# A change to a kernel

A Trainium2 kernel in raw Bass. Each change is traced through the code before it is run; then its result is given, and at the end why.

## The inputs

The reference program's inputs, by name, type and shape:

~~~text
x: float32 [2, 512, 128]
ctx_1024: float32 [2, 77, 128]
g_xattn: float32 [2]
g_ffn: float32 [2]
L0_xattn_w_sim: float32 [384]
L0_xattn_b_sim: float32 [1]
L0_xattn_W_qv: float32 [512, 128]
L0_xattn_b_qv: float32 [128]
L0_ffn_wg: float32 [128, 8]
L0_ffn_w1: float32 [8, 128, 512]
L0_ffn_b1: float32 [8, 512]
L0_ffn_w2: float32 [8, 512, 128]
L0_ffn_b2: float32 [8, 128]
L1_xattn_W_sq: float32 [128, 128]
L1_xattn_b_sq: float32 [128]
L1_xattn_W_sk: float32 [128, 128]
L1_xattn_b_sk: float32 [128]
L1_xattn_W_sv: float32 [128, 128]
L1_xattn_b_sv: float32 [128]
L1_xattn_W_so: float32 [128, 128]
L1_xattn_b_so: float32 [128]
L1_xattn_W_cq: float32 [128, 128]
L1_xattn_b_cq: float32 [128]
L1_xattn_W_ck: float32 [128, 128]
L1_xattn_b_ck: float32 [128]
L1_xattn_W_cv: float32 [128, 128]
L1_xattn_b_cv: float32 [128]
L1_xattn_W_co: float32 [128, 128]
L1_xattn_b_co: float32 [128]
L1_xattn_W_ff1: float32 [128, 512]
L1_xattn_b_ff1: float32 [512]
L1_xattn_W_ff2: float32 [512, 128]
L1_xattn_b_ff2: float32 [128]
L1_xattn_g_ln1: float32 [128]
L1_xattn_b_ln1: float32 [128]
L1_xattn_g_ln2: float32 [128]
L1_xattn_b_ln2: float32 [128]
L1_xattn_g_ln3: float32 [128]
L1_xattn_b_ln3: float32 [128]
L1_ffn_Wg: float32 [128, 24]
L1_ffn_W1: float32 [24, 128, 512]
L1_ffn_b1: float32 [24, 512]
L1_ffn_W2: float32 [24, 512, 128]
L1_ffn_b2: float32 [24, 128]
L1_ffn_ln_hid_w: float32 [4, 512]
L1_ffn_ln_hid_b: float32 [4, 512]
L1_ffn_ln_out_w: float32 [128]
L1_ffn_ln_out_b: float32 [128]
~~~

## The kernel

This version passes the check below. Parts that the changes do not touch are left out, as marked.

~~~python
from contextlib import ExitStack
import concourse.bass as bass
from concourse import mybir
F32 = mybir.dt.float32
BF16 = mybir.dt.bfloat16
U32 = mybir.dt.uint32
ALU = mybir.AluOpType
ACT = mybir.ActivationFunctionType
AX = mybir.AxisListType
P = 128
D = 128
B, SEQ = 2, 512
TB = SEQ // P
T = B * TB
N = B * SEQ
J = 77
NH, HD = 16, 8
HG = NH // 4
# ... lines 19 to 21 left out
E1, NG, C1 = 24, 4, 22
M1 = NG * C1
CG = E1 * C1
F1 = 512
# ... lines 26 to 30 left out
V_HW = V_B1 + E0 * F0 // P
V_HB = V_HW + NG * F1 // P
NV = V_HB + NG * F1 // P
(R_QV, R_SV, R_SO, R_CV, R_CO, R_FF2, R_LNW, R_LNB) = range(8)
(W_SQ, W_SK, W_SV, W_SO, W_CQ, W_CK, W_CV, W_CO) = range(8)
MU = 4 * TB
UNITS = B * HG
LEAD = 28
RING = (4, 5, 7)
KQ, KM = 72, 75
QUADS = E1 // 4
BLOCKS = 3
DVE_QUADS = (6, 8)
# ... lines 44 to 51 stand in the diff
    def step(self, ins):
        ins.then_inc(self.sem, 1)
        self.n += 1
        return self.n
    def wait(self, n=None):
        self.eng.wait_ge(self.sem, self.n if n is None else n)
    def link(self, ins):
        self.step(ins)
        self.wait()
def flamingo_kernel(nc, a, out):
    ctx = ExitStack()
    with ctx:
        def sb(name, shape, dt=F32):
            return ctx.enter_context(nc.sbuf_tensor(name, shape, dt))
        def sem(name):
            return ctx.enter_context(nc.semaphore(name))
        def sems(name, n):
            return [sem(f"{name}{i}") for i in range(n)]
        R0 = sb("R0", [P, 8192])
        w1_0 = R0[:, 0:4096].rearrange("p (e h) -> p e h", e=E0)
        w2_0 = R0[:, 4096:8192].rearrange("p (e m) -> p e m", e=E0 * 4)
        got1 = [R0[:, 2 * F1 * i:2 * F1 * (i + 1)].rearrange("p (k f) -> p k f", k=2) for i in range(4)]
# ... lines 74 to 76 left out
        slot1h = [R0[:, 5632 + CG // 2 * i:5632 + CG // 2 * (i + 1)].bitcast(BF16) for i in range(T)]
        R1 = sb("R1", [P, 24576])
        def r1(start, n, parts=P):
            return R1[0:parts, start:start + n]
# ... lines 81 to 94 left out
        slots0T = r1(11264, 2048)
        hid0 = [r1(13312 + 1024 * i, 1024).rearrange("p (f c) -> p f c", f=4) for i in range(2)]
        yrow0 = r1(15360, 2048).rearrange("p (a d) -> p a d", a=16)
        got0 = r1(17408, 2048).rearrange("p (t k d) -> p t k d", t=T, k=2)
        Q9 = r1(0, 8192).bitcast(BF16).rearrange("p (b h t) -> p b h t", b=B, h=NH)
        K9 = r1(8192, 8192).bitcast(BF16).rearrange("p (b h t) -> p b h t", b=B, h=NH)
        probs = [r1(16384 + 1024 * i, 1024) for i in range(4)]
        qparts = r1(20480, 1536).bitcast(BF16).rearrange("p (i t) -> p i t", i=3)
        kparts = r1(22016, 1536).bitcast(BF16).rearrange("p (i t) -> p i t", i=3)
        qmask = [r1(at, 512) for at in (16384, 16896, 23552, 24064)]
        krest = r1(19456, 512)
        qcT = r1(16384 + 2048, 1024)
        PT = [r1(8192 * b, 8192, J).rearrange("p (h t) -> p h t", h=NH) for b in range(B)]
        PC = 8 * J
        pc = [r1(16384 + PC * i, PC).rearrange("p (h j) -> p h j", h=8) for i in range(3)]
# ... lines 110 to 116 stand in the diff
        kbd = R3[:, :].rearrange("p (b h j) -> p b h j", b=B, h=NH)
        slots1T = R3[:, 0:E1 * M1 + 8]
        hid1T = [r1(4096 + E1 * M1 * f, E1 * M1 + 8) for f in range(3)] + [R3[:, 0:E1 * M1 + 8]]
        t1 = sb("t1", [P, T, D])
        t2 = sb("t2", [P, T, D])
        t3 = sb("t3", [P, T, D])
        xn = sb("xn", [P, T, D])
        xT = sb("xT", [P, N])
        attn = sb("attn", [P, T, D])
        attnT = sb("attnT", [P, N])
        flat = lambda tile: tile[:, :, :].rearrange("p t d -> p (t d)")
        x2, xres, xa = t1, t2, t3
        def top(tile):
            return tile.bitcast(BF16).rearrange("p (n two) -> p n two", two=2)[:, :, 1]
        sent_last = attnT[:, 0:512].bitcast(BF16).rearrange("p (t d) -> p t d", t=T)
        sent_rest = t3
# ... lines 133 to 139 stand in the diff
        ident = sb("ident", [P, P])
        ones_b = sb("ones_b", [P, P], BF16)
        before = sb("before", [P, P], BF16)
        rev = sb("rev", [P, E1])
        group_row = sb("group_row", [P, T])
        head_of = sb("head_of", [P, NH])
        early = [sb(f"early{i}", [P, E1 * 32]) for i in range(2)]
        zeros, mcol = early[0][:, 0:512], early[0][:, 512:512 + UNITS * MU].rearrange("p (u m) -> p u m", u=UNITS)
        cxT, imgT, rT, kcT = [early[1][:, B * J * i:B * J * (i + 1)] for i in range(4)]
        vrow, ones_f = early[0][0:NV, 640:768], early[1][:, 4 * B * J:4 * B * J + P]
# ... lines 150 to 152 left out
        wx_qk = sb("wx_qk", [P, 2, P])
        vcol = sb("vcol", [P, NV])
        bias = sb("bias", [P, 8, D])
# ... lines 156 to 165 left out
        vaug = sb("vaug", [P, T, NH, HD + 1])
# ... lines 167 to 181 left out
        rdl = sb("rdl", [P, T * E1])
        rkey = sb("rkey", [P, T * E1])
        rtmp = sb("rtmp", [P, T * E1])
        oh = [sb(f"oh{k}", [P, T * E1], BF16) for k in range(2)]
# ... lines 186 to 188 left out
        gate = [sb(f"gate{k}", [P, 2, T]) for k in range(2)]
        ring = [R2[:, 512 * i:512 * i + 512] for i in range(4)] + [ff1[:, :], ff2[:, :, :].rearrange("p k d -> p (k d)")]
        yblock = [[ring[2 * i][:, 0:4 * D], ring[2 * i + 1][:, 0:2 * D]] for i in range(BLOCKS)]
        HP = 3 * F1 // 2
        hpieces = [v[:, 0:HP] for v in (
            R0[:, 4096:4096 + HP], R0[:, 4096 + HP:4096 + 2 * HP], vaug[:, :, :, :].rearrange("p t h d -> p (t h d)"),
# ... lines 195 to 202 stand in the diff
        disp0_d = nc.dram_tensor("disp0_d", (E0 * C0, W0), F32).ap()
        y0_d = nc.dram_tensor("y0_d", (2 * N, D), F32).ap()
        q_d = nc.dram_tensor("q_d", (B, HG, 3, 3, 32, SEQ), BF16).ap()
        k_d = nc.dram_tensor("k_d", (B, HG, 3, 32, SEQ), BF16).ap()
        h1_d = nc.dram_tensor("h1_d", (BLOCKS * QUADS * P, F1), F32).ap()
        y1_d = nc.dram_tensor("y1_d", (BLOCKS * QUADS * P, D), F32).ap()
        pool_self, dve_self, act_self = sem("pool_self"), sem("dve_self"), sem("act_self")
        consts = sem("consts")
        ld_x, ld_cx, ld_vec, ld_gate = sem("ld_x"), sem("ld_cx"), sem("ld_vec"), sem("ld_gate")
        ld_wqv, ld_bias, ld_wx, ld_w0 = sem("ld_wqv"), sem("ld_bias"), sem("ld_wx"), sem("ld_w0")
        ld_ff, ld_hid, ld_W1, ld_W2 = sem("ld_ff"), sem("ld_hid"), sem("ld_W1"), sem("ld_W2")
# ... lines 214 to 223 left out
        w_tp, wT_ready, wsum_mm, hqT_ready, prodT_ready, w14_ready, hcq_mm, x1_ready = (
            sem("w_tp"), sem("wT_ready"), sem("wsum_mm"), sem("hqT_ready"), sem("prodT_ready"),
            sem("w14_ready"), sem("hcq_mm"), sem("x1_ready"))
        logits_mm, route_sub, route_exp, onehot, loc_mm, rows_ready, grow_ready = (
            sem("logits_mm"), sem("route_sub"), sem("route_exp"), sem("onehot"), sem("loc_mm"), sem("rows_ready"),
# ... lines 229 to 236 left out
        qk_mm, v_mm, qk_ready, q_parts, k_parts, v_ready = (
            sem("qk_mm"), sem("v_mm"), sem("qk_ready"), sem("q_parts"), sem("k_parts"), sem("v_ready"))
# ... lines 239 to 243 left out
        s2_mm, s2_exp, pv_mm, oT_ready, o_tp, o_norm = (
            sem("s2_mm"), sem("s2_exp"), sem("pv_mm"), sem("oT_ready"), sem("o_tp"), sem("o_norm"))
        attn_tp, attnT_ready, proj_mm, xa_ready = sem("attn_tp"), sem("attnT_ready"), sem("proj_mm"), sem("xa_ready")
        qc_mm, qc_ready, c_mm, c_sub, c_exp, c_tp, c_PT, c_pv = (
            sem("qc_mm"), sem("qc_ready"), sem("c_mm"), sem("c_sub"), sem("c_exp"), sem("c_tp"), sem("c_PT"), sem("c_pv"))
        ff_mm, ff_gelu, ff2_mm, x4_ready = sem("ff_mm"), sem("ff_gelu"), sem("ff2_mm"), sem("x4_ready")
        y_rest = sem("y_rest")
        y_parts, slot_onehot, disp_mm = sem("y_parts"), sem("slot_onehot"), sem("disp_mm")
# ... lines 252 to 263 stand in the diff
        act_quads = [i for i in range(BLOCKS * QUADS) if i not in DVE_QUADS]
        def wait_quad_copied(eng, i):
            if i in DVE_QUADS:
                eng.wait_ge(h1_dve, DVE_QUADS.index(i) + 1)
            else:
                eng.wait_ge(h1_act, act_quads.index(i) + 1)
        def wait_block_copied(eng, blk, part):
            eng.wait_ge(y1_act, 2 * blk + part + 1)
        def wait_block_stored(eng, blk):
            if blk < 2:
                eng.wait_ge(h1_wr[2 + blk], 16 * (QUADS // 2) + 32)
            else:
                eng.wait_ge(y1_wr, 32)
        def wait_half_stored(eng, blk, half):
            eng.wait_ge(h1_wr[2 * (blk % 2) + half], 16 * (QUADS // 2) * (blk // 2 + 1))
# ... lines 279 to 302 left out
        def _(sp):
# ... lines 304 to 307 left out
            sp.dma_start(gates[:, 0:2], row(a["g_xattn"]).to_broadcast([P, 2])).then_inc(ld_gate, 16)
            sp.dma_start(gates[:, 2:4], row(a["g_ffn"]).to_broadcast([P, 2])).then_inc(ld_gate, 16)
            sp.dma_start(bsim[:, :], row(a["L0_xattn_b_sim"])).then_inc(ld_gate, 16)
            sp.dma_start(wqv, a["L0_xattn_W_qv"].rearrange("(k p) n -> p k n", p=P)).then_inc(ld_wqv, 16)
            for r, name in enumerate(("L0_xattn_b_qv", "L1_xattn_b_sv", "L1_xattn_b_so", "L1_xattn_b_cv", "L1_xattn_b_co",
                                      "L1_xattn_b_ff2", "L1_ffn_ln_out_w", "L1_ffn_ln_out_b")):
                sp.dma_start(bias[:, r, :], row(a[name]).to_broadcast([P, D])).then_inc(ld_bias, 16)
            sp.dma_start(b2_0.rearrange("p e d -> p (e d)"),
                         row(a["L0_ffn_b2"].rearrange("e d -> (e d)")).to_broadcast([P, E0 * D])).then_inc(ld_bias, 16)
# ... lines 317 to 330 left out
            sp.dma_start(disp0_d.rearrange("(p a) d -> p a d", p=P),
                         empty.unsqueeze(1).to_broadcast([P, 16, W0])).then_inc(zeroed, 16)
# ... lines 333 to 336 left out
            sp.dma_start(y0_d.rearrange("(p a) d -> p (a d)", p=P).rearrange("p (a z) -> p a z", z=512),
                         zeros[:, 0:512].unsqueeze(1).to_broadcast([P, 4, 512])).then_inc(y0_zeroed, 16)
# ... lines 339 to 346 left out
            sp.dma_start(K9[KQ:KM, :, :, :].rearrange("p b h (u q) -> p (b h u) q", q=P),
                         ones_b[KQ:KM, :].unsqueeze(1).to_broadcast([3, NH * T, P])).then_inc(ld_ones, 16)
            def store_keys(b, hg):
                rows, cols = slice(32 * hg, 32 * hg + 32), slice(b * SEQ, (b + 1) * SEQ)
                sp.dma_start(k_d[b, hg].rearrange("i p t -> p i t"), kparts[rows, :, cols]).then_inc(part_wr[hg != 1], 16)
            def store_queries(b, hg):
                rows, cols = slice(32 * hg, 32 * hg + 32), slice(b * SEQ, (b + 1) * SEQ)
                for copy in range(3):
                    sp.dma_start(q_d[b, hg, :, copy].rearrange("i p t -> p i t"),
                                 qparts[rows, :, cols]).then_inc(part_wr[hg != 1], 16)
# ... lines 357 to 397 left out
            load_max(1)
            store_queries(1, 2)
            store_queries(1, 3)
            load_packed(1, 0)
            load_packed(1, 1)
# ... lines 403 to 416 stand in the diff
                if blk >= 2 and s % 3 == 0:
                    wait_half_stored(sp, blk - 2, s // 3)
                sp.dma_start(h1_d[P * i:P * (i + 1), :], ring[s]).then_inc(h1_wr[2 * (blk % 2) + s // 3], 16)
            for blk in range(BLOCKS):
                for part, (first, count) in enumerate(((0, 4), (4, 2))):
                    at = P * (QUADS * blk + first)
                    wait_block_copied(sp, blk, part)
                    sp.dma_start(y1_d[at:at + P * count, :].rearrange("(a p) d -> p a d", p=P),
                                 yblock[blk][part].rearrange("p (a d) -> p a d", a=count)).then_inc(
                                     h1_wr[2 + blk] if blk < 2 else y1_wr, 16)
# ... lines 427 to 431 left out
        def _(pool):
# ... lines 433 to 469 left out
            for b in range(B):
# ... lines 471 to 473 left out
                g.tensor_tensor(sent_last[:, half, :].rearrange("p t d -> p (t d)"), rest, top(rest),
                                ALU.subtract).then_inc(y_parts, 1)
# ... lines 476 to 494 left out
            def split(full, rest, parts, b):
                cols = slice(b * SEQ, (b + 1) * SEQ)
# ... lines 497 to 502 left out
            split(qf, qf[:, 0:SEQ], qparts, 0).then_inc(q_parts, 1)
            for u in range(UNITS):
# ... lines 505 to 508 left out
                g.tensor_tensor(mparts[:, u, 2, :], mneg[:, :], mparts[:, u, 1, :], ALU.subtract).then_inc(max_parts, 1)
                if u == 0:
                    pool.wait_ge(qk_ready, K_1)
                    split(kf, kf[:, SEQ:N], kparts, 1).then_inc(k_parts, 1)
                    pool.wait_ge(qk_ready, Q_1)
                    split(qf, qf[:, SEQ:N], qparts, 1).then_inc(q_parts, 1)
                    pool.wait_ge(qk_ready, V_1)
                    values1 = vaug[:, TB:T, :, 0:HD]
                    g.tensor_tensor(values1, values1, bias[:, R_SV, :].rearrange("p (h d) -> p h d", h=NH).unsqueeze(1).to_broadcast(
                        [P, TB, NH, HD]), ALU.add).then_inc(v_ready, 1)
                if u == 2:
                    pool.wait_ge(ln_out, 3 * T)
                    for t in range(T):
                        me.step(g.tensor_scalar(xres[:, t, :], x2[:, t, :], mv[:, t, 0:1], rstds[:, 0, t:t + 1],
                                                ALU.subtract, ALU.mult))
# ... lines 524 to 529 stand in the diff
                cleared = me.step(g.memset(weights[:, :], 0.0))
            me.wait(cleared)
            g.iota(slot_iota.rearrange("p (e c) -> p e c", c=C1), [[0, E1], [1, C1]], base=0, channel_multiplier=0, allow_small_or_imprecise_dtypes=True).then_inc(consts, 1)
            pool.wait_ge(grow_ready, 1)
            def last_rest(u):
                pool.wait_ge(hid_r1, u + 1)
                g.tensor_tensor(hlast[u % 6], hrest[u % 6], top(hrest[u % 6]), ALU.subtract).then_inc(hid_p3, 1)
            def last_weights():
                pool.wait_ge(slot_onehot, T * ONEHOT_EXPERTS + T)
                pool.wait_ge(comb_ready, 1)
                for b in range(B):
                    t = NG - 1 + TB * b
                    first = C1 * (NG - 1) - 32 * (BLOCKS - 1)
                    g.tensor_tensor(early[b][:, :].rearrange("p (e m) -> p e m", m=32)[:, :, first:first + C1],
                                    slot1h[t].rearrange("p (e c) -> p e c", c=C1),
                                    comb[:, t, :].unsqueeze(2).to_broadcast([P, E1, C1]), ALU.mult).then_inc(w_ready, 1)
            for q in range(T):
                gr, t = q // 2, paired[q]
                blk = min(gr, BLOCKS - 1)
# ... lines 549 to 552 left out
                if q % 2 == 0 and gr < BLOCKS:
                    for half in range(2):
                        wait_half_stored(pool, blk, half)
                if q >= 4:
                    pool.wait_ge(hvar, q - 3)
# ... lines 558 to 564 left out
            for q, t in enumerate(paired[:T - B]):
                blk = q // 2
                if q % 2 == 0:
                    wait_block_stored(pool, blk)
# ... lines 569 to 572 left out
        def _(act):
            s = nc.scalar
            def evac_xT(i, v, batches=range(B), at=None):
                for b in batches:
# ... lines 577 to 579 left out
                    if v is None:
                        s.copy(dst, src).then_inc(xT_ready, 1)
# ... lines 582 to 591 left out
            s.copy(wsim[:, :], ps[:, 2, B * J:B * J + 3]).then_inc(ctx_ready, 1)
# ... lines 593 to 595 left out
            s.activation(simrow[:, :], ps[0:1, 3, 0:B * J], ACT.Identity, bias=bsim[:, 0:1]).then_inc(ctx_ready, 1)
# ... lines 597 to 605 left out
            for b in range(B):
                act.wait_ge(w_tp, b + 1)
                s.copy(simT[:, b * SEQ:(b + 1) * SEQ], ps[0:J, 6 + b, :]).then_inc(wT_ready, 1)
            for b in range(B):
                act.wait_ge(wsum_mm, b + 1)
                s.copy(hqT[:, b * SEQ:(b + 1) * SEQ], bank(b)).then_inc(hqT_ready, 1)
# ... lines 612 to 617 left out
            for b in range(B):
                half = slice(b * TB, (b + 1) * TB)
                act.wait_ge(ln_out, T + TB * (b + 1))
                s.copy(sent[1][:, half, 0:D], sent[0][:, half, 0:D]).then_inc(sent_ready, 1)
            route_exps(0, E0)
            act.wait_ge(cx_tp, 3)
            s.copy(vcol[:, :], ps[:, 7, 0:NV]).then_inc(vcol_ready, 1)
            act.wait_ge(vcol_ready, 1)
            act.wait_ge(kc_mm, 1)
            s.activation(kcT[:, :], ps[:, 0, 0:B * J], ACT.Identity, bias=vcol[:, V_BCK:V_BCK + 1]).then_inc(kc_ready, 1)
            def evac_slots0(c):
                act.wait_ge(slots0_tp, c + 1)
                s.copy(slots0T[:, 512 * c:512 * c + 512], bank(c % 2)).then_inc(slots0T_ready, 1)
            evac_slots0(0)
            for e in range(E0):
# ... lines 633 to 640 left out
                for f in range(2):
                    ins = s.activation(hid0[e % 2][:, f, :], ps[:, 2 + 2 * (e % 2), f * C0:(f + 1) * C0], ACT.Relu,
                                       bias=vcol[:, V_B1 + 4 * e + f:V_B1 + 4 * e + f + 1])
# ... lines 644 to 649 left out
            def evac_projection(b, n):
                full, parts, vec, bk = ((kf, kparts, V_BSK, 3), (qf, qparts, V_BSQ, 2))[n]
                cols = slice(b * SEQ, (b + 1) * SEQ)
                act.wait_ge(qk_mm, 2 * b + n + 1)
                s.activation(full[:, cols], bank(bk), ACT.Identity, bias=vcol[:, vec:vec + 1])
                s.activation(parts[:, 0, cols], bank(bk), ACT.Identity, bias=vcol[:, vec:vec + 1]).then_inc(qk_ready, 1)
            def evac_masked(h):
                act.wait_ge(vc_ready, 2)
                act.wait_ge(qk_mm, 2)
# ... lines 659 to 673 left out
            s.copy(vaug[:, TB:T, :, 0:HD], bank(0).rearrange("p (t h d) -> p t h d", t=TB, h=NH)).then_inc(qk_ready, 1)
            def evac_oT(u, produced, count):
# ... lines 676 to 678 left out
                s.copy(oT[u % 2], bank(6)).then_inc(oT_ready, 1)
            for st in range(TB * UNITS + 1):
                for idx in (2 * st, 2 * st + 1):
                    if st < TB * UNITS:
                        act.wait_ge(s2_mm, idx + 1)
                        if idx >= 4:
                            act.wait_ge(pv_mm, (idx - 4) // 2 + 1)
# ... lines 686 to 693 left out
            def evac_attnT(i, b, at):
                act.wait_ge(attn_tp, 2 * i + b + 1)
                s.copy(attnT[:, b * SEQ:(b + 1) * SEQ], bank(at)).then_inc(attnT_ready, 1)
            def evac_qcT(b, at):
                act.wait_ge(qc_mm, b + 1)
                s.activation(qcT[:, b * SEQ:(b + 1) * SEQ], bank(at), ACT.Identity,
                             bias=vcol[:, V_BCQ:V_BCQ + 1]).then_inc(qc_ready, 1)
# ... lines 701 to 729 left out
            def gelu(b, f):
                act.wait_ge(ff_mm, 4 * b + f + 1)
                s.activation(geluT[:, f, b * SEQ:(b + 1) * SEQ], bank(4 * (1 - b) + f), ACT.Gelu,
                             bias=vcol[:, V_BFF1 + f:V_BFF1 + f + 1]).then_inc(ff_gelu, 1)
# ... lines 734 to 741 left out
            def half_of(tile, b):
                return tile[:, b * TB:(b + 1) * TB, :].rearrange("p t d -> p (t d)")
            def next_part1(i, b):
                act.wait_ge(y_rest, REST1[i, b])
                s.copy(half_of(yparts[:, i], b), bank(REST_BANK[i, b])).then_inc(y_parts, 1)
# ... lines 747 to 756 left out
            def evac_slots1(gr):
                act.wait_ge(disp_mm, B * (gr + 1))
                bk = 6 * (gr % 2)
                s.copy(slots1T[:, 0:E1 * M1].rearrange("p (a e m) -> p a e m", a=2, m=M1)[:, :, :, C1 * gr:C1 * (gr + 1)],
                       ps[:, bk:bk + 2, 0:CG // 2].rearrange("p a (e c) -> p a e c", c=C1)).then_inc(slots1T_ready, 1)
            def copy_quad(i):
                blk, slot = i // QUADS, i % QUADS
                act.wait_ge(h1_mm, i + 1)
                if blk >= 1:
                    wait_half_stored(act, blk - 1, slot // 3)
                s.copy(ring[slot], bank(W1_BANKS[i % 3])).then_inc(h1_act, 1)
            def hid_std(q):
                act.wait_ge(hvar, q + 1)
                s.activation(tmp8[:, q:q + 1], tmp8b[:, q:q + 1], ACT.Sqrt).then_inc(hstd, 1)
            def evac_hidden(c):
                gr, f = c // 4, c % 4
                act.wait_ge(hdisp_mm, c + 1)
                bk = chunk_bank(c)
                s.activation(hid1T[f][:, 0:E1 * M1].rearrange("p (a e m) -> p a e m", a=2, m=M1)[:, :, :, C1 * gr:C1 * (gr + 1)],
                             ps[:, bk:bk + 2, 0:CG // 2].rearrange("p a (e c) -> p a e c", c=C1), ACT.Relu,
                             bias=vcol[:, V_HB + c:V_HB + c + 1], scale=vcol[:, V_HW + c:V_HW + c + 1]).then_inc(hid1T_ready, 1)
            evac_slots1(0)
# ... lines 779 to 796 stand in the diff
            def copy_quads(first, last):
                for i in range(first, last + 1):
                    copy_quad(i)
            copy_quad(7)
            copy_quads(9, 10)
            hid_std(0)
            copy_quads(11, 13)
            hid_std(1)
            copy_quads(14, 17)
            evac_hidden(0)
            hid_std(2)
            evac_hidden(1)
# ... lines 809 to 830 stand in the diff
            for i, gr in enumerate(out_order):
                if i == 1:
                    copy_block(2, 0)
                    copy_block(2, 1)
                act.wait_ge(ln_stats, 12 + i + 1)
                s.activation(std[:, 0, gr::TB], var_eps[:, 0, gr::TB], ACT.Sqrt).then_inc(ln_std, 1)
        @block.vector
        def _(dve):
            me = Chain(dve, dve_self)
            v = nc.vector
            def stats(src, i, b, again=False):
                half = slice(b * TB, (b + 1) * TB)
                for t in range(b * TB, (b + 1) * TB):
                    me.step(v.bn_stats(st6[:, t, :], src[:, t, :]))
# ... lines 845 to 859 left out
            def scale_tile(src, dst, t, again=False):
                v.tensor_scalar(dst[:, t, 0:D], src[:, t, :], mv[:, t, 0:1], rstds[:, int(again), t:t + 1],
                                ALU.subtract, ALU.mult).then_inc(ln_out, 1)
# ... lines 863 to 874 left out
            for b in range(B):
# ... lines 876 to 880 left out
                v.tensor_tensor(simA[:, half, :], sim, mx[:, half].unsqueeze(2).to_broadcast([P, TB, J]),
                                ALU.subtract).then_inc(sim_sub, 1)
# ... lines 883 to 898 left out
            v.tensor_tensor(small[:, 8:16].rearrange("p (b t) -> p b t", b=B), mx.rearrange("p (b t) -> p b t", b=B),
                            ps[:, 4, 0:B].unsqueeze(2).to_broadcast([P, B, TB]), ALU.subtract).then_inc(batt_sub, 1)
# ... lines 901 to 916 left out
            for b in range(B):
                dve.wait_ge(hqT_ready, b + 1)
                half = slice(b * SEQ, (b + 1) * SEQ)
                v.tensor_tensor(prodT[:, half], hqT[:, half], xT[:, half], ALU.mult).then_inc(prodT_ready, 1)
# ... lines 921 to 947 left out
            def route(i, E, C, logits, loc_of):
# ... lines 949 to 954 left out
                dve.wait_ge(logits_mm, i + 1)
# ... lines 956 to 1023 left out
            for b in range(B):
                half = slice(b * TB, (b + 1) * TB)
                dve.wait_ge(ln_out, T + TB * (b + 1))
                v.tensor_tensor(sent_rest[:, half, :], sent[0][:, half, 0:D], sent[0][:, half, :].bitcast(BF16)[:, :, 1:2 * D:2],
                                ALU.subtract).then_inc(y_rest, 1)
# ... lines 1029 to 1039 left out
            for e in range(E0 + 1):
# ... lines 1041 to 1048 left out
                if e >= 1:
                    dve.wait_ge(y0_mm, e)
                    v.tensor_tensor(yrow0[:, 2 * e - 2:2 * e, :], ps[:, 6 + (e - 1) % 2, 0:2 * D].rearrange("p (a d) -> p a d", a=2),
                                    b2_0[:, e - 1:e, :].to_broadcast([P, 2, D]), ALU.add).then_inc(y0_row, 1)
# ... lines 1053 to 1071 left out
            def row_max(n):
# ... lines 1073 to 1075 left out
                v.tensor_reduce(mcol[:, u, col:col + 1], bank(ring_bank("row", n)), AX.X, ALU.max).then_inc(s1_max, 1)
# ... lines 1077 to 1101 left out
            for st in range(TB * UNITS + 1):
# ... lines 1103 to 1109 left out
                if st == ATTN0_STEP:
                    dve.wait_ge(attn_tp, 1)
                    v.tensor_copy(attnT[:, 0:SEQ], bank(ring_bank("attn", 0))).then_inc(attnT_ready, 1)
# ... lines 1113 to 1119 left out
            for un in range(2 * T):
# ... lines 1121 to 1131 left out
                v.tensor_tensor(pc[un % 3].rearrange("p (b h) j -> p b h j", b=2), sc,
                                m.unsqueeze(3).to_broadcast([P, 2, 4, J]), ALU.subtract).then_inc(c_sub, 1)
# ... lines 1134 to 1149 left out
            v.tensor_scalar(neg_ident, ident[:, :], -1.0, None, ALU.mult).then_inc(y_rest, 1)
            x4 = t3
            for b in range(B):
# ... lines 1153 to 1159 left out
                scale_of(x4, xn, 5, b)
            def half_of(tile, b):
                return tile[:, b * TB:(b + 1) * TB, :].rearrange("p t d -> p (t d)")
            route(1, E1, C1, ps[:, 2, 0:T * E1].rearrange("p (t e) -> p t e", e=E1),
                  lambda k: ps[:, 3 + k, 0:T * E1].rearrange("p (t e) -> p t e", e=E1))
            ohe = [oh[k][:, :].rearrange("p (t e) -> p t e", e=E1) for k in range(2)]
            g1 = gate[1]
            me.step(v.tensor_tensor(comb[:, :, :], ohe[0], g1[:, 0, :].unsqueeze(2).to_broadcast([P, T, E1]), ALU.mult))
            kk = rkey[:, :].rearrange("p (t e) -> p t e", e=E1)
            me.link(v.tensor_tensor(kk, ohe[1], g1[:, 1, :].unsqueeze(2).to_broadcast([P, T, E1]), ALU.mult))
            v.tensor_tensor(comb[:, :, :], comb[:, :, :], kk, ALU.add).then_inc(comb_ready, 1)
            lnw = bias[:, R_LNW, :]
            me.step(v.tensor_scalar(lnw, lnw, tg[:, 3:4], None, ALU.mult))
# ... lines 1173 to 1182 stand in the diff
                wait_half_stored(dve, blk - 1, slot // 3)
# ... lines 1184 to 1199 stand in the diff
                me.link(v.bn_aggr(mv[:, q, :], st6[:, q, :]))
                v.tensor_scalar(tmp8b[:, q:q + 1], mv[:, q, 1:2], MOE_EPS, None, ALU.add).then_inc(hvar, 1)
                dve.wait_ge(hstd, q + 1)
                me.link(v.reciprocal(rstd[:, q:q + 1], tmp8[:, q:q + 1]))
                me.link(v.tensor_scalar(inner, inner, mv[:, q, 0:1], rstd[:, q:q + 1], ALU.subtract, ALU.mult))
                v.tensor_tensor(rest, inner, top(inner), ALU.subtract).then_inc(hid_r1, 1)
            c = 4 * NG - 1
            tail = hid1T[3][:, 0:E1 * M1].rearrange("p (a e m) -> p a e m", a=2, m=M1)[:, :, :, C1 * (NG - 1):M1]
            dve.wait_ge(hdisp_mm, c + 1)
            me.link(v.tensor_scalar(tail, ps[:, chunk_bank(c):chunk_bank(c) + 2, 0:CG // 2].rearrange("p a (e c) -> p a e c", c=C1),
                                    vcol[:, V_HW + c:V_HW + c + 1], vcol[:, V_HB + c:V_HB + c + 1], ALU.mult, ALU.add))
            v.tensor_scalar(tail, tail, 0.0, None, ALU.max).then_inc(hid1T_dve, 1)
            for i, gr in enumerate(out_order):
                pair = [gr + TB * b for b in range(B)]
                if gr == NG - 1:
# ... lines 1215 to 1237 left out
        def _(pe):
            m = nc.tensor
            def tp(dst, src, k):
                return m.transpose(dst, src, ident[0:k, 0:k])
            def spin(columns, at=1):
                m.matmul(ps[:, at, 0:columns], ones_b[:, :], zeros[:, 0:columns // 2].bitcast(BF16), start=True, stop=True)
            def transpose_tiles(src, ready, first, done, batches=range(B), at=None):
                for b in batches:
                    for s in range(TB):
                        if ready is not None:
                            pe.wait_ge(ready, first + b * TB + s + 1)
# ... lines 1249 to 1260 left out
            tp(ps[:, 2, B * J:B * J + 3], wsim_row[:, :], 3).then_inc(cx_tp, 1)
# ... lines 1262 to 1279 left out
            def weight_transposes(b):
# ... lines 1281 to 1283 left out
                ins.then_inc(w_tp, 1)
            spins(4)
            pe.wait_ge(simmax, B)
            tp(ps[0:T, 0, 0:P], small[:, 0:T], P).then_inc(mrow_tp, 1)
            spins(3)
            pe.wait_ge(mrow_max, 1)
            tp(ps[0:1, 1, 0:T], small[0:T, 46:47], T).then_inc(mrow_tp, 1)
# ... lines 1291 to 1302 left out
            for b in range(B):
                pe.wait_ge(wT_ready, b + 1)
                m.matmul(bank(b), cx[:, b, :], simT[:, b * SEQ:(b + 1) * SEQ], start=True, stop=True).then_inc(wsum_mm, 1)
# ... lines 1306 to 1323 left out
            ins.then_inc(logits_mm, 1)
# ... lines 1325 to 1342 left out
            tp(ps[:, 7, V_BSQ:V_BSK + 1], vrow_qk[:, :], 2).then_inc(cx_tp, 1)
# ... lines 1344 to 1354 left out
            def one_hot_dispatch(c):
# ... lines 1356 to 1359 left out
                for part in range(3):
# ... lines 1361 to 1364 left out
                    for t in range(T):
                        if part == 0:
                            pe.wait_ge(slot_onehot, 2 * (T * c + t + 1))
                        rows = (top(sent[0][:, t, 0:D]), top(sent_rest[:, t, :]), sent_last[:, t, :])[part]
# ... lines 1369 to 1406 left out
            def project_heads(b, n):
# ... lines 1408 to 1410 left out
                m.matmul(bank(3 - n), wx_qk[:, 1 - n, :], xT[:, b * SEQ:(b + 1) * SEQ], start=True, stop=True).then_inc(qk_mm, 1)
# ... lines 1412 to 1439 left out
            def max_transpose(u):
                pe.wait_ge(s1_max, MU * (u + 1))
                ring_free("max", u)
                tp(ps[0:MU, ring_bank("max", u), 0:P], mcol[:, u, :], P).then_inc(max_tp, 1)
# ... lines 1444 to 1454 left out
            def values(st):
# ... lines 1456 to 1466 left out
                ins.then_inc(pv_mm, 1)
# ... lines 1468 to 1539 left out
            pe.wait_ge(s1_max, MU * UNITS)
            def cross_queries(b, at):
                pe.wait_ge(xT_ready, 6 + b + 1)
                m.matmul(bank(at), wx[:, W_CQ, :], xT[:, b * SEQ:(b + 1) * SEQ], start=True, stop=True).then_inc(qc_mm, 1)
# ... lines 1544 to 1641 left out
            gate_products(1).then_inc(logits_mm, 1)
# ... lines 1643 to 1663 left out
            def dispatch(gr):
                if gr >= 2:
                    pe.wait_ge(slots1T_ready, gr - 1)
                if gr == 2:
                    wait_quad_copied(pe, QUADS - 1)
                for b in range(B):
                    pe.wait_ge(slot_onehot, T * ONEHOT_EXPERTS + B * gr + b + 1)
                    for part in range(3):
                        for half in range(2):
                            ins = m.matmul(ps[:, 6 * (gr % 2) + half, 0:CG // 2], yparts[:, part, gr + TB * b, :] if part else top(xn[:, gr + TB * b, :]),
                                           slot1h[gr + TB * b][:, half * (CG // 2):(half + 1) * (CG // 2)],
                                           start=(b == 0 and part == 0), stop=(b == B - 1 and part == 2))
                    ins.then_inc(disp_mm, 1)
            def first_product(blk, half):
                pe.wait_ge(slots1T_ready, min(blk + 2, NG))
# ... lines 1679 to 1735 stand in the diff
                for half in range(2):
                    ins = m.matmul(ps[:, chunk_bank(4 * gr + f) + half, 0:CG // 2],
                                   rows[:, f * P:(f + 1) * P],
                                   slot1h[gr + TB * b][:, half * (CG // 2):(half + 1) * (CG // 2)],
                                   start=(b == 0 and part == 0), stop=(b == B - 1 and part == 2))
                return ins
            def hidden_group(gr):
                pe.wait_ge(hid_p3, 2 * gr + 2)
                for f in range(4):
# ... lines 1745 to 1784 stand in the diff
            pe.wait_ge(hvar, T)
            pe.wait_ge(hid_p3, T - 1)
            for part in range(3):
                for f in range(3):
                    dispatch_hidden(gr, f, 0, part)
            pe.wait_ge(hid_r1, T)
            for part in range(2):
                for f in range(3):
                    dispatch_hidden(gr, f, 1, part)
# ... lines 1794 to 1811 stand in the diff
                    for i in quads:
                        ins = m.matmul(ps[:, 4, b * D:(b + 1) * D], lastT[b][:, i, :],
                                       yblock[blk][part][:, i % 4 * D:(i % 4 + 1) * D],
                                       start=(b == 0 and i == 0), stop=(b == B - 1 and i == QUADS - 1))
            ins.then_inc(wsum_mm, 1)
# ... lines 1817 to 1831 left out
~~~

## The check

Each version is built for the chip and then run in the instruction-level simulator with its race detector on. The run must end, and the outputs must be finite and agree with the reference within bounds. A version can fail by a data race, a semaphore race, a deadlock, NaN or inf, wrong values, a read of memory that it has not written, or a refusal by the build. The simulator fills memory that was never written with NaN and refuses most reads of bytes that still belong to an earlier tile.

## Change 1, to the kernel above

~~~diff
--- before.py
+++ after.py
@@ -44,8 +44,9 @@
 W1_BANKS = (2, 3, 1)
 ONEHOT_EXPERTS = 4
 ATTN0_STEP = 27
-BIAS_BANK = (5, 4, 6, 7, 5, 4, 6, 7)
-BLOCK_BANK = (2, 6, 2)
+PART_BANK = 4
+LAST_BANK = 5
+BLOCK_BANK = (6, 6, 2)
 class Chain:
     def __init__(self, eng, sem):
         self.eng, self.sem, self.n = eng, sem, 0
@@ -110,7 +111,8 @@
         W1 = r1(0, 12288).rearrange("p (e f) -> p e f", e=E1)
         W2 = r1(12288, 12288).rearrange("p (e m) -> p e m", e=E1 * 4)
         got2 = r1(0, 1536).rearrange("p (t k d) -> p t k d", t=T - B, k=2)
-        lastT = [r1(1536 + 768 * b, 768).rearrange("p (i t) -> p i t", i=QUADS) for b in range(B)]
+        lastT_flat = r1(1536, 1536)
+        lastT = [lastT_flat[:, 768 * b:768 * (b + 1)].rearrange("p (i t) -> p i t", i=QUADS) for b in range(B)]
         R2 = sb("R2", [P, 2048])
         oT = [R2[:, 512 * i:512 * i + 512] for i in range(2)]
         R3 = sb("R3", [P, B * NH * J])
@@ -133,7 +135,6 @@
         expert_iota = attnT[:, 512:512 + C0 // 2].bitcast(BF16)
         pair1h = [v.bitcast(BF16).rearrange("p (t e c) -> p t e c", t=T, e=2) for v in (R2[:, :], r1(9216, 2048))]
         qf, kf = flat(attn), attnT[:, :]
-        combT = attnT[0:E1, :]
         neg_ident = flat(t2)[:, 0:64].bitcast(BF16)
         hsum = [flat(tile)[:, F1 * i:F1 * (i + 1)] for tile in (t2, attn) for i in range(2)] + [
             r1(3072 + F1 * i, F1) for i in range(2)]
@@ -195,8 +196,12 @@
             wx[:, :, :].rearrange("p w d -> p (w d)"), r1(4096 + 3 * E1 * M1, HP), r1(4096 + 3 * E1 * M1 + HP, HP))]
         hrest = [v[:, 0:F1] for v in hpieces]
         hlast = [v[:, F1:HP].bitcast(BF16) for v in hpieces]
-        b1_1 = xT[0:E1, 0:F1]
-        b2_1 = xT[0:E1, F1:F1 + D]
+        KB = 96
+        bstage = R0[0:KB, 0:F1 + D]
+        bhigh = R0[0:KB, F1 + D:(F1 + D) * 3 // 2].bitcast(BF16)
+        b1_parts = wx_qk[:, :, :].rearrange("p w d -> p (w d)")[0:KB, :].bitcast(BF16)
+        b2_parts = bias[0:KB, R_QV, 0:D // 2].bitcast(BF16)
+        of_slot = vaug[:, :, :, :].rearrange("p t h d -> p (t h d)")[0:KB, HP:HP + 16 * E1].bitcast(BF16)
         comb = xT[:, 640:640 + T * E1].rearrange("p (t e) -> p t e", t=T)
         ps = ctx.enter_context(nc.psum_tensor("ps", [P, 8, 512], F32))
         bank = lambda i: ps[:, i, :]
@@ -252,12 +257,11 @@
         slots1T_ready, h1_mm, h1_act, h1_dve = (
             sem("slots1T_ready"), sem("h1_mm"), sem("h1_act"), sem("h1_dve"))
         h1_wr = sems("h1_wr", 4)
-        comb_ready, comb_tp, combT_ready, hb_mm, hvar, hstd = (
-            sem("comb_ready"), sem("comb_tp"), sem("combT_ready"), sem("hb_mm"), sem("hvar"), sem("hstd"))
+        comb_ready, bias_ready, hvar, hstd = sem("comb_ready"), sem("bias_ready"), sem("hvar"), sem("hstd")
         hid1T_dve = sem("hid1T_dve")
         hid_r1, hid_p3, hdisp_mm, hid1T_ready = (
             sem("hid_r1"), sem("hid_p3"), sem("hdisp_mm"), sem("hid1T_ready"))
-        y1_mm, y1_act, y1_dve, y1_wr = sem("y1_mm"), sem("y1_act"), sem("y1_dve"), sem("y1_wr")
+        y1_mm, y1_act, y1_wr = sem("y1_mm"), sem("y1_act"), sem("y1_wr")
         out_ready, out_done = sem("out_ready"), sem("out_done")
         N_VEC, N_BIAS, N_WX = 14, 9, 10
         paired = [gr + TB * b for gr in range(NG) for b in range(B)]
@@ -403,14 +407,14 @@
             load_max(2)
             load_packed(1, 2)
             load_packed(1, 3)
+            for part in range(3):
+                sp.dma_start(bstage[32 * part:32 * part + E1, 0:F1], a["L1_ffn_b1"]).then_inc(ld_hid, 16)
+                sp.dma_start(bstage[32 * part:32 * part + E1, F1:F1 + D], a["L1_ffn_b2"]).then_inc(ld_hid, 16)
             for u in range(3, UNITS):
                 load_max(u)
             sp.wait_ge(o_norm, 4 * HG)
             sp.dma_start(W1, a["L1_ffn_W1"].rearrange("e m h -> m e h")).then_inc(ld_W1, 16)
             sp.dma_start(W2, a["L1_ffn_W2"].rearrange("e (k f) m -> f (e k) m", f=P)).then_inc(ld_W2, 16)
-            sp.wait_ge(logits_mm, 2)
-            sp.dma_start(b1_1, a["L1_ffn_b1"]).then_inc(ld_hid, 16)
-            sp.dma_start(b2_1, a["L1_ffn_b2"]).then_inc(ld_hid, 16)
             for i in range(BLOCKS * QUADS):
                 blk, s = i // QUADS, i % QUADS
                 wait_quad_copied(sp, i)
@@ -524,6 +528,26 @@
                     me.wait()
                     g.tensor_tensor(xres[:, :, :], xres[:, :, :], bias[:, R_SO:R_SO + 1, :].to_broadcast([P, T, D]),
                                     ALU.add).then_inc(xres_ready, 1)
+            pool.wait_ge(qk_mm, 2 * B)
+            for parts in (b1_parts, b2_parts):
+                me.step(g.memset(parts, 0.0))
+            pool.wait_ge(ld_hid, 16 * 6)
+            me.link(g.tensor_copy(bhigh, bstage))
+            for parts, at in ((b1_parts, 0), (b2_parts, F1)):
+                me.step(g.tensor_copy(parts[0:E1, :], bhigh[0:E1, at:at + (D if at else F1)]))
+            me.link(g.tensor_tensor(bstage, bstage, bhigh, ALU.subtract))
+            me.link(g.tensor_copy(bhigh, bstage))
+            for parts, at in ((b1_parts, 0), (b2_parts, F1)):
+                cols = slice(at, at + (D if at else F1))
+                me.step(g.tensor_copy(parts[32:32 + E1, :], bhigh[32:32 + E1, cols]))
+                me.step(g.tensor_tensor(parts[64:64 + E1, :], bstage[64:64 + E1, cols], bhigh[64:64 + E1, cols], ALU.subtract))
+            pool.wait_ge(pv_mm, TB * UNITS)
+            for part in range(3):
+                rows = slice(32 * part, 32 * part + 32)
+                ins = g.tensor_copy(of_slot[rows, :].rearrange("p (e c) -> p e c", c=32),
+                                    ident[rows, 32 * part:32 * part + E1].unsqueeze(2).to_broadcast([32, E1, 32]))
+            ins.then_inc(bias_ready, 1)
+            pool.wait_ge(bias_ready, 1)
             pool.wait_ge(c_mm, 2 * T)
             g.memset(slots1T[:, E1 * M1:E1 * M1 + 8], 0.0).then_inc(consts, 1)
             for weights in early:
@@ -779,18 +803,13 @@
             evac_slots1(1)
             for i in range(QUADS):
                 copy_quad(i)
-            for b in range(B):
-                act.wait_ge(comb_tp, b + 1)
-                s.copy(combT[:, b * SEQ:(b + 1) * SEQ], ps[0:E1, 4 + b, :]).then_inc(combT_ready, 1)
             evac_slots1(2)
             evac_slots1(3)
-            def copy_last(b):
-                act.wait_ge(w_tp, B + b + 1)
-                s.copy(lastT[b][:, 0:4, :].rearrange("p i t -> p (i t)"), bank(2 * b))
-                s.copy(lastT[b][:, 4:QUADS, :].rearrange("p i t -> p (i t)"),
-                       ps[:, 2 * b + 1, 0:(QUADS - 4) * P]).then_inc(wT_ready, 1)
+            def copy_last(i):
+                act.wait_ge(w_tp, B + i + 1)
+                s.copy(lastT_flat[:, 512 * i:512 * (i + 1)], bank(LAST_BANK + i)).then_inc(wT_ready, 1)
             def copy_block(blk, part):
-                act.wait_ge(y1_mm, B + 2 * blk + part + 1)
+                act.wait_ge(y1_mm, 2 * blk + part + 1)
                 for half in range(2):
                     wait_half_stored(act, BLOCKS - 1, half)
                 s.copy(yblock[blk][part], ps[:, BLOCK_BANK[blk] + part, 0:(4, 2)[part] * D]).then_inc(y1_act, 1)
@@ -809,22 +828,19 @@
             evac_hidden(2)
             evac_hidden(3)
             hid_std(3)
-            copy_last(0)
-            copy_last(1)
+            for i in range(3):
+                copy_last(i)
+            evac_hidden(4)
             hid_std(4)
-            evac_hidden(4)
-            evac_hidden(5)
-            evac_hidden(6)
+            for c in range(5, 8):
+                evac_hidden(c)
             hid_std(5)
-            evac_hidden(7)
             copy_block(0, 0)
+            copy_block(0, 1)
             hid_std(6)
-            copy_block(0, 1)
             evac_hidden(8)
             hid_std(7)
-            for c in range(9, 12):
-                evac_hidden(c)
-            for c in range(12, 15):
+            for c in range(9, 15):
                 evac_hidden(c)
             copy_block(1, 0)
             copy_block(1, 1)
@@ -1173,10 +1189,6 @@
             me.link(v.tensor_scalar(bias[:, R_LNB, :], bias[:, R_LNB, :], tg[:, 3:4], None, ALU.mult))
             me.step(v.tensor_tensor(t1[:, :, :], t3[:, :, :], bias[:, R_LNB:R_LNB + 1, :].to_broadcast([P, T, D]), ALU.add))
             z = xn
-            def add_bias_rows():
-                for b in range(B):
-                    dve.wait_ge(y1_mm, b + 1)
-                    v.tensor_tensor(half_of(z, b), bank(2 * b), half_of(xn, b), ALU.add).then_inc(y1_dve, 1)
             for i in DVE_QUADS:
                 blk, slot = i // QUADS, i % QUADS
                 dve.wait_ge(h1_mm, i + 1)
@@ -1184,16 +1196,12 @@
                 v.tensor_copy(ring[slot], bank(W1_BANKS[i % 3])).then_inc(h1_dve, 1)
             for q in range(T):
                 t = paired[q]
-                if q == 2:
-                    add_bias_rows()
                 dve.wait_ge(gathered[t], 32)
-                dve.wait_ge(hb_mm, q + 1)
                 if q >= 6:
                     dve.wait_ge(hdisp_mm, 4 * ((q - 6) // 2 + 1))
                 inner, rest = hsum[q % 6], hrest[q % 6]
-                partial = bank(BIAS_BANK[q])
-                me.link(v.scalar_tensor_tensor(out=partial, in0=got1[q % 4][:, 0, :], scalar=g1[:, 0, t:t + 1],
-                                               in1=partial, op0=ALU.mult, op1=ALU.add))
+                partial = bank(PART_BANK)
+                me.link(v.tensor_scalar(partial, got1[q % 4][:, 0, :], g1[:, 0, t:t + 1], None, ALU.mult))
                 me.link(v.scalar_tensor_tensor(out=inner, in0=got1[q % 4][:, 1, :], scalar=g1[:, 1, t:t + 1],
                                                in1=partial, op0=ALU.mult, op1=ALU.add))
                 me.link(v.bn_stats(st6[:, q, :], inner))
@@ -1679,57 +1687,28 @@
                 for i in range(QUADS * blk + 3 * half, QUADS * blk + 3 * half + 3):
                     if i >= 3:
                         wait_quad_copied(pe, i - 3)
+                    quad = i % QUADS
+                    m.matmul(bank(W1_BANKS[i % 3]), of_slot[:, P * quad:P * (quad + 1)], b1_parts, start=True, stop=False)
                     for j in range(4):
-                        e = 4 * (i % QUADS) + j
+                        e = 4 * quad + j
                         ins = m.matmul(ps[32 * j:32 * j + 32, W1_BANKS[i % 3], :], slots1T[:, M1 * e + 32 * blk:M1 * e + 32 * blk + 32], W1[:, e, :],
-                                       start=True, stop=True)
+                                       start=False, stop=True)
                     ins.then_inc(h1_mm, 1)
-            def hidden_bias(q):
-                t = paired[q]
-                if q == 0:
-                    pe.wait_ge(combT_ready, 2)
-                if q >= 4:
-                    pe.wait_ge(hvar, max(i for i in range(q) if BIAS_BANK[i] == BIAS_BANK[q]) + 1)
-                m.matmul(bank(BIAS_BANK[q]), combT[:, t * P:(t + 1) * P], b1_1[:, :], start=True, stop=True).then_inc(hb_mm, 1)
-            def spin_b():
-                m.matmul(ps[:, 1, 0:CG // 2], ones_b[:, :], slot1h[0][:, 0:CG // 2], start=True, stop=True)
             dispatch(0)
             dispatch(1)
             pe.wait_ge(ld_W1, 16)
             pe.wait_ge(consts, 3)
+            pe.wait_ge(bias_ready, 1)
             first_product(0, 0)
             first_product(0, 1)
-            pe.wait_ge(comb_ready, 1)
-            for t in range(T):
-                ins = tp(ps[0:E1, 4 + t // TB, (t % TB) * P:(t % TB + 1) * P], comb[:, t, :], P)
-                if t % TB == TB - 1:
-                    ins.then_inc(comb_tp, 1)
             dispatch(2)
             dispatch(3)
             first_product(1, 0)
-            pe.wait_ge(ld_hid, 32)
-            hidden_bias(0)
             first_product(1, 1)
-            hidden_bias(1)
-            pe.wait_ge(slots1T_ready, NG)
             first_product(2, 0)
-            hidden_bias(2)
             first_product(2, 1)
-            def output_bias(b):
-                for s in range(TB):
-                    ins = m.matmul(ps[:, 2 * b, s * D:(s + 1) * D], combT[:, (TB * b + s) * P:(TB * b + s + 1) * P], b2_1[:, :],
-                                   start=True, stop=True)
-                ins.then_inc(y1_mm, 1)
-            output_bias(0)
-            hidden_bias(3)
-            wait_quad_copied(pe, BLOCKS * QUADS - 3)
-            output_bias(1)
             for i in range(BLOCKS * QUADS - 3, BLOCKS * QUADS):
                 wait_quad_copied(pe, i)
-            for q in (4, 5):
-                for i in range(3):
-                    spin_b()
-                hidden_bias(q)
             def dispatch_hidden(gr, f, b, part):
                 q = (2 * gr + b) % 6
                 rows = (top(hsum[q]), top(hrest[q]), hlast[q])[part]
@@ -1745,40 +1724,39 @@
                     c = 4 * gr + f
                     if c >= 2:
                         pe.wait_ge(hid1T_ready, c - 1)
-                    if c in (4, 5):
-                        pe.wait_ge(wT_ready, B + c - 3)
-                    if (gr, f) == (2, 1):
-                        for part in range(2):
-                            wait_block_copied(pe, 0, part)
                     for b in range(B):
                         for part in range(3):
                             ins = dispatch_hidden(gr, f, b, part)
                     ins.then_inc(hdisp_mm, 1)
-            def second_product(blk, first, last):
-                for quad in range(first, last):
+            def second_bias(blk):
+                for quad in range(QUADS):
+                    m.matmul(ps[:, BLOCK_BANK[blk] + quad // 4, quad % 4 * D:(quad % 4 + 1) * D],
+                             of_slot[:, P * quad:P * (quad + 1)], b2_parts, start=(quad % 4 == 0), stop=False)
+            def second_products(blk, f):
+                for quad in range(QUADS):
                     part = quad // 4
-                    for f in range(4):
-                        for j in range(4):
-                            e = 4 * quad + j
-                            ins = m.matmul(ps[32 * j:32 * j + 32, BLOCK_BANK[blk] + part, quad % 4 * D:(quad % 4 + 1) * D],
-                                           hid1T[f][:, M1 * e + 32 * blk:M1 * e + 32 * blk + 32], W2[:, 4 * e + f, :],
-                                           start=(f == 0), stop=(f == 3))
-                    if quad in (3, 5):
+                    for j in range(4):
+                        e = 4 * quad + j
+                        ins = m.matmul(ps[32 * j:32 * j + 32, BLOCK_BANK[blk] + part, quad % 4 * D:(quad % 4 + 1) * D],
+                                       hid1T[f][:, M1 * e + 32 * blk:M1 * e + 32 * blk + 32], W2[:, 4 * e + f, :],
+                                       start=False, stop=(f == 3 and quad in (3, 5)))
+                    if f == 3 and quad in (3, 5):
                         ins.then_inc(y1_mm, 1)
-            pe.wait_ge(y1_dve, B)
             hidden_group(0)
             for b in range(B):
                 pe.wait_ge(w_ready, 3 + b)
-                pe.wait_ge(hid1T_ready, 3 + b)
                 for i in range(QUADS):
-                    ins = tp(ps[:, 2 * b + i // 4, i % 4 * P:(i % 4 + 1) * P], early[b][:, P * i:P * (i + 1)], P)
-                ins.then_inc(w_tp, 1)
-            hidden_bias(6)
-            hidden_bias(7)
+                    k = QUADS * b + i
+                    ins = tp(ps[:, LAST_BANK + k // 4, k % 4 * P:(k % 4 + 1) * P], early[b][:, P * i:P * (i + 1)], P)
+                    if k % 4 == 3:
+                        ins.then_inc(w_tp, 1)
             hidden_group(1)
-            pe.wait_ge(hid1T_ready, 8)
+            pe.wait_ge(wT_ready, B + 3)
+            second_bias(0)
             pe.wait_ge(ld_W2, 16)
-            second_product(0, 0, 6)
+            for f in range(4):
+                pe.wait_ge(hid1T_ready, 4 + f + 1)
+                second_products(0, f)
             hidden_group(2)
             gr = NG - 1
             pe.wait_ge(hid1T_ready, 4 * gr)
@@ -1794,18 +1772,25 @@
             pe.wait_ge(hid_p3, T)
             for f in range(3):
                 dispatch_hidden(gr, f, 1, 2).then_inc(hdisp_mm, 1)
-            second_product(1, 0, 1)
+            for part in range(2):
+                wait_block_copied(pe, 0, part)
+            second_bias(1)
+            for f in range(2):
+                second_products(1, f)
             pe.wait_ge(hid1T_ready, 4 * gr + 1)
             for b in range(B):
                 for part in range(3):
                     ins = dispatch_hidden(gr, 3, b, part)
             ins.then_inc(hdisp_mm, 1)
-            second_product(1, 1, 6)
+            for f in range(2, 4):
+                second_products(1, f)
             pe.wait_ge(hid1T_ready, 4 * NG - 1)
+            second_bias(2)
+            for f in range(3):
+                second_products(2, f)
             pe.wait_ge(hid1T_dve, 1)
-            second_product(2, 0, 6)
+            second_products(2, 3)
             blk = BLOCKS - 1
-            pe.wait_ge(wT_ready, 2 * B)
             for part, quads in enumerate((range(0, 4), range(4, QUADS))):
                 wait_block_copied(pe, blk, part)
                 for b in range(B):
~~~

### Trace

1. The diff, hunk by hunk:
 - Constants: `BIAS_BANK` goes; `PART_BANK = 4`, `LAST_BANK = 5`, `BLOCK_BANK = (6, 6, 2)`.
 - R1: `lastT_flat` covers columns 1536:3072, and `lastT` becomes views of it. `combT` goes.
 - New views: `bstage` R0[0:96, 0:640], `bhigh` R0 columns 640:960, `b1_parts` on `wx_qk`, `b2_parts` on `bias` row R_QV, `of_slot` on the tail of `vaug`.
 - Semaphores: `bias_ready` arrives; `comb_tp`, `combT_ready`, `hb_mm`, `y1_dve` go.
 - SP: six early `ld_hid` loads replace two late ones.
 - Pool: a three-way bf16 split of the biases, then `of_slot`.
 - ACT: `copy_last` becomes three copies, and the evacuations are reordered.
 - DVE: `add_bias_rows` goes, and the partial is a plain product in bank 4.
 - PE: bias matmuls open the groups in `first_product` and `second_bias`. The transposes move to banks 5 to 7, and the second products are split by f.

2. Shapes. `wx_qk` holds 256 fp32, hence 512 bf16, which is F1. `b2_parts` holds 64 fp32, hence 128 bf16, which is D. `vaug` is 8·16·9 = 1152 columns, and HP + 16·24 = 768 + 384 = 1152. As bf16 that is 768 = 24·32 columns. `hpieces` takes vaug columns 0:768, so the two are disjoint.

3. Does `of_slot` select the right expert? Row 32·part + k, column 32e + c gets `ident[32*part+k, 32*part+e]`, which is 1 only for k = e. Quad columns `P*quad + 32j + c` name e = 4·quad + j, the expert of output rows 32j. The contraction over 96 rows adds the three parts. Rows 24 to 31 of each part are zeroed by the memset of `b1_parts` and `b2_parts`, and the selector is zero there too.

4. Pool split ordering. The two memsets are steps. `me.link(g.tensor_copy(bhigh, bstage))` then waits for the full count, memsets included. The part 0 copies precede a linked subtract, so the later overwrite of `bhigh` is ordered after them. The subtract is linked before the second conversion, and that one before the part 1 and part 2 writes. `tensor_copy(bhigh, bstage)` also reads rows 24 to 31, which no bias load writes. `w1_0` is a 128-partition view of R0[:, 0:4096] for the layer-0 weights, so those rows should hold old data (its load is not printed), and they reach no `parts` row. `ld_hid` reaches 6·16 = 96, the value waited for.

5. Overwritten old contents. `wx_qk` is read by `project_heads`, and `pool.wait_ge(qk_mm, 2 * B)` covers all four of those matmuls. Bias row R_QV belongs to layer 0, which precedes them. The `vaug` tail is guarded by `pool.wait_ge(pv_mm, TB * UNITS)`, 32 increments. PE waits `bias_ready` before `first_product(0, 0)`. The earlier Pool writes carry no `bias_ready` increment, but the last `link` and FIFO work per core precede it. The final part copies are on other cores than the last `of_slot` copy (partitions 64 to 95), so the single increment leans on in-order completion. The Trainium skill's GPSIMD page says that cores may run ahead of each other, yet completion joins all eight, and each core is FIFO. A core reports the last instruction only after its own earlier ones, so this closes.

6. R0 staging. Could the early loads or the Pool work meet another user of R0[:, 0:960]? `got1[0]` is written by later Pool gathers, after `me.wait(cleared)`. Layer 0's `w1_0` readers precede the `qk_mm` work. The definitions at lines 74 to 76 and of `geluT` are left out. The printed Pool code publishes nothing between the split and `bias_ready`, so an R0 tile written by another engine in feed-forward would be unordered with it. The deciding lines are not printed; this remains open.

7. First product accumulation. The bf16 bias matmul has `start=True` on a whole bank with 128 output partitions, clearing and then setting all 512 columns. Each of the four fp32 matmuls covers a different quadrant with `start=False`, so each adds onto the bias. By the PSUM page of the Trainium skill these flags give accumulation. Quad i = 3 reuses bank 2 and waits for quad 0; i = 17 waits for quad 14.

8. Second product. `second_bias` at quad 0 clears the bank and writes columns 0:128; quads 1 to 3 find clear bits and overwrite. Quad 4 starts the second bank. The products then all use `start=False`. At f = 3, quads 3 and 5 each increment `y1_mm`, giving 1, 2 then 3, 4 then 5, 6, as `copy_block` expects with the B offset removed.

9. Hidden columns. Block 0 uses columns 0:32, groups 0 and 1; its f waits 4 + f + 1, so chunk 4 + f has been evacuated. Block 1 uses 32:64, groups 1 and 2, and `hid1T_ready` 12 precedes it. Block 2 needs group 3: chunks 12 to 14 by count 15, and chunk 15 by `hid1T_dve` before f = 3.

10. Does `second_bias(2)` on banks 2 and 3 overwrite chunk 15 before DVE reads it? `chunk_bank` is not printed. Chunks 12, 13 and 14 are open together, and chunk 15 waits only for `hid1T_ready` 13, meaning chunk 12 is out. Its PSUM pair can therefore only be chunk 12's. Chunk 13 or 14 may hold banks 2 and 3, and count 15 covers both. If the pair were 2 and 3 for chunk 12, this would fail; ascending pairs 0, 2, 4 are the natural reading, unconfirmed.

11. Last weights. k = 0..11 fill banks 5, 6, 7 with increments at k = 3, 7, 11, so `w_tp` goes from 2 to 5. Dispatch's use of 6 and 7 ended before `first_product(2, 0)`, which waits for four slot evacuations. `pe.wait_ge(wT_ready, B + 3)` precedes `second_bias(0)`. Block 1 reuses 6 and 7 after both `wait_block_copied(pe, 0, part)`. `lastT_flat` lies over W1, whose quads were copied out earlier.

12. Bank 4. DVE's partial is written and read only on DVE with links between; PE's later use follows `pe.wait_ge(hvar, T)`. The removed `hb_mm` and `hvar` waits served the removed matmuls. The output sum now gets b2 through the gathered and final rows, weighted by the gates as `comb` did.

13. Cycles? After evacuations 0 to 3 and `hid_std(3)`, ACT waits for the transposes, which PE issues right after group 0. Group 1's chunk 4 needs count 3, already given. `hid_std(5)` waits for DVE q = 5 with no later ACT work involved. `copy_block(0, ...)` follows evacuation 7, the last that block 0 needs. `hid_std(7)` needs `hdisp_mm` 4 and `hstd` 7, both earlier. Chunk 13 onward needs nothing behind `copy_block(1, 0)`. No cycle appears.

14. Weighing: the printed lines show no certain fault. The riskiest new access is the `bstage` and `bhigh` use of R0[:, 0:960], ordered after layer 0 by `qk_mm` but with no printed edge toward a feed-forward user; a race there is the main alternative. The accumulation itself is closed by `start=False` after the full-bank bias. The forecast is a pass, with clear doubt over R0.

Verdict before the run: it passes the check (chance of passing: 56 in 100).

### Result

The version passed the check. It also gave the right result on a Trainium2 chip.

## Why change 1 passed

A near version failed with a data race:

~~~text
RaceCondition: Serialization hazard (Pool instruction with Q7 core 0 writing SBUF partitions 32-47 then Pool instruction with Q7 core 2 writing SBUF partitions 32-47): the earlier instruction is Pool instruction #132 and engine Pool is only synchronized with Pool instructions through #126 when the current instruction issues; two Q7 cores both reading, or both writing, the same 16 SBUF partitions at the same time can corrupt data and hang the Pool engine (seen on trn2 hardware). Make the Pool engine wait for the earlier instruction's completion before it issues the current one.
Earlier instruction:
[cut]
~~~

From that version to this one:

~~~diff
--- before.py
+++ after.py
@@ -548,4 +548,5 @@
                                     ident[rows, 32 * part:32 * part + E1].unsqueeze(2).to_broadcast([32, E1, 32]))
             ins.then_inc(bias_ready, 1)
+            pool.wait_ge(bias_ready, 1)
             pool.wait_ge(c_mm, 2 * T)
             g.memset(slots1T[:, E1 * M1:E1 * M1 + 8], 0.0).then_inc(consts, 1)
@@ -1731,5 +1732,5 @@
                 for quad in range(QUADS):
                     m.matmul(ps[:, BLOCK_BANK[blk] + quad // 4, quad % 4 * D:(quad % 4 + 1) * D],
-                             of_slot[:, P * quad:P * (quad + 1)], b2_parts, start=True, stop=False)
+                             of_slot[:, P * quad:P * (quad + 1)], b2_parts, start=(quad % 4 == 0), stop=False)
             def second_products(blk, f):
                 for quad in range(QUADS):
@@ -1739,5 +1740,5 @@
                         ins = m.matmul(ps[32 * j:32 * j + 32, BLOCK_BANK[blk] + part, quad % 4 * D:(quad % 4 + 1) * D],
                                        hid1T[f][:, M1 * e + 32 * blk:M1 * e + 32 * blk + 32], W2[:, 4 * e + f, :],
-                                       start=False, stop=(f == 3))
+                                       start=False, stop=(f == 3 and quad in (3, 5)))
                     if f == 3 and quad in (3, 5):
                         ins.then_inc(y1_mm, 1)
~~~

The easiest place to break is the Pool stretch that builds `of_slot`. A Pool instruction's Q7 cores are counted from its start partition, so all three `g.tensor_copy(of_slot[rows, :]...` calls (starts 0, 32, 64) run on cores 0 and 1. The next Pool instruction, `g.memset(slots1T[:, E1 * M1:E1 * M1 + 8], 0.0)`, starts at 0 and puts core 2 on partitions 32-47. The message states the rule: two cores must not write the same 16 partitions unless Pool first waits for the earlier instruction.

`pool.wait_ge(bias_ready, 1)`, fed by the last copy, provides that wait. The near version lacked it. The count fits: if #126 is the last linked copy, four split instructions follow, and #132 is likely the copy starting at 32. The partner is likely the memset, as the message's second half is cut. `pool.wait_ge(c_mm, 2 * T)` waits on PE, not on Pool's own work.

The near version also had `start=True` for every quad in `second_bias`. By the PSUM skill page each such matmul clears the bank's bits, so later `start=False` products would likely overwrite the bias of quads 0 to 2 and 4 (not run alone). `start=(quad % 4 == 0)` clears once per bank. The `stop` change has no observable effect on hardware by that page.

The trace in hindsight. The forecast was right, but the trace never tested the core hazard between the `of_slot` copies and the following full-partition memset, nor named the Pool-side `pool.wait_ge(bias_ready, 1)`.

Step 5 is false in "The final part copies are on other cores than the last `of_slot` copy": the part copies start at 32 and 64 and cover 24 partitions, so they use cores 0 and 1, as does that copy.

Steps 7 and 8 treat the accumulation correctly. Step 6's doubt about R0 rested on left-out lines; the passing run shows no race there. Step 10 guessed at the unprinted `chunk_bank`; the run shows no fault there, though the actual banks remain unseen. Step 4's account of rows 24 to 31 also rested on an unprinted load.

To carry over. When Pool instructions with different start partitions are added, map each one's Q7 cores from its own start and check for a Pool wait before the next instruction that puts another core on the same 16 partitions. When bias matmuls over the same quadrants open several column groups in one PSUM bank, check that only the first in that bank has `start=True`.
